# Folding the gate weights into the output projection: gate logits from an extended Wo and a per-pair x product, with the gate setup moved into the prologue

A Trainium2 kernel in raw Bass, reviewed for correctness before it was run.

## The reference

~~~python
import numpy as np
import jax
import jax.numpy as jnp
def _softmax(x, axis=-1):
    return jax.nn.softmax(x, axis=axis)
def _gelu(x):
    return jax.nn.gelu(x, approximate=True)
def _silu(x):
    return jax.nn.silu(x)
def _sigmoid(x):
    return jax.nn.sigmoid(x)
def _layernorm(x, axis=-1, eps=1e-05):
    m = jnp.mean(x, axis=axis, keepdims=True)
    v = jnp.var(x, axis=axis, keepdims=True)
    return (x - m) / jnp.sqrt(v + eps)
def _scatter_add(tgt, idx, src, axis=0):
    return tgt.at[idx].add(src)
def _segment_sum(src, seg, n):
    return jax.ops.segment_sum(src, seg, n)
kernel_name = 'mk_seq_postln_d1_jaxref_r8_02c4b4'
def setup_inputs(seed: int=0):
    np.random.seed(seed)
    _w = jnp.asarray
    def _L0_attn_setup():
        import jax, jax.numpy as jnp
        import numpy as np
        DIM = 128
        HEADS = 16
        DIM_HEAD = DIM // HEADS
        LATENT = DIM // 4
        SCALE = DIM_HEAD ** (-0.5)
        key = jax.random.key(seed)
        ks = jax.random.split(key, 8)
        B, S = (2, 256)
        init = lambda k, shape, fan_in: jax.random.normal(k, shape, jnp.float32) * fan_in ** (-0.5)
        return {'x': jax.random.normal(ks[0], (B, S, DIM), jnp.float32), 'Wq': init(ks[1], (DIM, DIM), DIM), 'bq': jnp.zeros((DIM,), jnp.float32), 'Wl': init(ks[2], (DIM, LATENT), DIM), 'bl': jnp.zeros((LATENT,), jnp.float32), 'Wk': init(ks[3], (LATENT, DIM), LATENT), 'bk': jnp.zeros((DIM,), jnp.float32), 'Wv': init(ks[4], (LATENT, DIM), LATENT), 'bv': jnp.zeros((DIM,), jnp.float32), 'Wo': init(ks[5], (DIM, DIM), DIM), 'bo': jnp.zeros((DIM,), jnp.float32)}
    _L0_attn_in = _L0_attn_setup()
    def _L0_ffn_setup():
        import jax, jax.numpy as jnp
        import numpy as np
        B, L, H, E, FF, C = (4, 256, 128, 8, 512, 2)
        key = jax.random.key(seed)
        ks = jax.random.split(key, 6)
        s = 0.02
        return {'x': jax.random.normal(ks[0], (B, L, H), dtype=jnp.float32), 'Wg': jax.random.normal(ks[1], (H, E), dtype=jnp.float32) * s, 'W1': jax.random.normal(ks[2], (E, H, FF), dtype=jnp.float32) * s, 'b1': jnp.zeros((E, FF), dtype=jnp.float32), 'W2': jax.random.normal(ks[3], (E, FF, H), dtype=jnp.float32) * s, 'b2': jnp.zeros((E, H), dtype=jnp.float32)}
    _L0_ffn_in = _L0_ffn_setup()
    _d = {'L0_attn_x': _L0_attn_in['x'], 'L0_attn_Wq': _L0_attn_in['Wq'], 'L0_attn_bq': _L0_attn_in['bq'], 'L0_attn_Wl': _L0_attn_in['Wl'], 'L0_attn_bl': _L0_attn_in['bl'], 'L0_attn_Wk': _L0_attn_in['Wk'], 'L0_attn_bk': _L0_attn_in['bk'], 'L0_attn_Wv': _L0_attn_in['Wv'], 'L0_attn_bv': _L0_attn_in['bv'], 'L0_attn_Wo': _L0_attn_in['Wo'], 'L0_attn_bo': _L0_attn_in['bo'], 'L0_ffn_Wg': _L0_ffn_in['Wg'], 'L0_ffn_W1': _L0_ffn_in['W1'], 'L0_ffn_b1': _L0_ffn_in['b1'], 'L0_ffn_W2': _L0_ffn_in['W2'], 'L0_ffn_b2': _L0_ffn_in['b2']}
    _x0 = _d['L0_attn_x']
    _d['L0_attn_x'] = jax.random.normal(jax.random.fold_in(jax.random.key(seed), 1), (16, 256, 128), dtype=_x0.dtype)
    del _x0
    return _d
def reference(L0_attn_x, L0_attn_Wq, L0_attn_bq, L0_attn_Wl, L0_attn_bl, L0_attn_Wk, L0_attn_bk, L0_attn_Wv, L0_attn_bv, L0_attn_Wo, L0_attn_bo, L0_ffn_Wg, L0_ffn_W1, L0_ffn_b1, L0_ffn_W2, L0_ffn_b2):
    def _L0_attn_ref(x, Wq, bq, Wl, bl, Wk, bk, Wv, bv, Wo, bo):
        import jax, jax.numpy as jnp
        import numpy as np
        DIM = 128
        HEADS = 16
        DIM_HEAD = DIM // HEADS
        LATENT = DIM // 4
        SCALE = DIM_HEAD ** (-0.5)
        B, S, D = x.shape
        H, Dh = (HEADS, DIM_HEAD)
        q = (x @ Wq + bq).reshape(B, S, H, Dh)
        latent = x @ Wl + bl
        k = (latent @ Wk + bk).reshape(B, S, H, Dh)
        v = (latent @ Wv + bv).reshape(B, S, H, Dh)
        scores = jnp.einsum('bihd,bjhd->bhij', q, k) * SCALE
        attn = jax.nn.softmax(scores, axis=-1)
        out = jnp.einsum('bhij,bjhd->bihd', attn, v).reshape(B, S, D)
        out = out @ Wo + bo
        return out
    def _L0_ffn_ref(x, Wg, W1, b1, W2, b2):
        import jax, jax.numpy as jnp
        import numpy as np
        B, L, H, E, FF, C = (4, 256, 128, 8, 512, 2)
        b, l, h = x.shape
        e = Wg.shape[1]
        n = b * l
        k = min(max(int(n * C / e), 1), n)
        xt = x.reshape(n, h)
        S = jax.nn.sigmoid(xt @ Wg).T
        G, I = jax.lax.top_k(S, k)
        ex = xt[I]
        hid = jax.nn.gelu(jnp.einsum('ekh,ehf->ekf', ex, W1) + b1[:, None, :], approximate=False)
        out = (jnp.einsum('ekf,efh->ekh', hid, W2) + b2[:, None, :]) * G[..., None]
        new_x = jnp.zeros_like(xt).at[I.reshape(-1)].add(out.reshape(-1, h))
        return new_x.reshape(b, l, h)
    x = L0_attn_x
    x = _layernorm(x + _L0_attn_ref(x, L0_attn_Wq, L0_attn_bq, L0_attn_Wl, L0_attn_bl, L0_attn_Wk, L0_attn_bk, L0_attn_Wv, L0_attn_bv, L0_attn_Wo, L0_attn_bo), axis=-1)
    x = _layernorm(x + _L0_ffn_ref(x, L0_ffn_Wg, L0_ffn_W1, L0_ffn_b1, L0_ffn_W2, L0_ffn_b2), axis=-1)
    return x
_drawn_inputs = setup_inputs
def setup_inputs(seed=0):
    import zlib
    import numpy as np
    out = dict(_drawn_inputs(seed))
    spreads = {'L0_attn_bq': (0.0, 0.436),
     'L0_attn_bl': (0.0, 0.1),
     'L0_attn_bk': (0.0, 0.8),
     'L0_attn_bv': (0.0, 0.1),
     'L0_attn_bo': (0.0, 0.1),
     'L0_ffn_b1': (0.0, 0.427),
     'L0_ffn_b2': (0.0, 0.1)}
    factors = {}
    for name, (base, spread) in spreads.items():
        noise = np.random.default_rng([zlib.crc32(name.encode()), seed]).standard_normal(out[name].shape)
        drawn = base * np.exp(spread * noise) if base else spread * noise
        out[name] = jnp.asarray(drawn.astype(out[name].dtype))
    for name, factor in factors.items():
        out[name] = (out[name] * factor).astype(out[name].dtype)
    return out
~~~

## The kernel before

This version passed the check below.

Parts that the change does not touch are left out, as marked.

~~~python
from contextlib import ExitStack
import concourse.bass as bass
from concourse import mybir
P = 128
ALU = mybir.AluOpType
ACT = mybir.ActivationFunctionType
AX = mybir.AxisListType.X
F32 = mybir.dt.float32
F32R = mybir.dt.float32r
BF16 = mybir.dt.bfloat16
F16 = mybir.dt.float16
I32 = mybir.dt.int32
U32 = mybir.dt.uint32
BATCHES, SEQ, D = 16, 256, 128
HEADS, DH, LATENT = 16, 8, 32
EXPERTS, FF = 8, 512
TOKENS = BATCHES * SEQ
CAPACITY = TOKENS * 2 // EXPERTS
TILES = TOKENS // P
PAIRS = BATCHES // 2
NPART = TILES * EXPERTS
SCALE = DH ** -0.5
EPS = 1e-5
NR = NG = 4
TERMS = 3
GATED = D + EXPERTS
CHUNKS = CAPACITY // P
SEARCH_STEPS = 12
FBLK = FF // P
SPARSE = EXPERTS - 1
DENSE = SPARSE
WINDOW = 3
SEARCH_UNITS, PRODUCT_UNITS = 3, (8, 6)
GROUPS = [(0, 2), (2, SPARSE - 2)]
HOT_TILES = [16, 4]
HOT_PARTS = [TILES // tiles for tiles in HOT_TILES]
EARLY_TURN = (1, 6)
BLOCKS = [[(0, 2)], [(2, 4), (6, SPARSE - 6)]]
TURN_CHUNK = 3
ID_BASE = TOKENS // 2
ALL_HEADS = BATCHES * HEADS
LEAD = 14
AFTER_PV = LEAD + HEADS + 2
PREP_AT = {"xT": -6, "k": -4, "q": -1, "v": 25}
MAX_AT = 5
TAIL_AT = {"norm": 3, "oT": 6, "y": 10, "xcT": 14, "logits": 18}
STATS_AT, RAW_AT, WG_AT = 12, 2, 10
SLOTS, LOAD_X_AT = 3, 4
N_PERMS = 4 * 2
PREP_STEPS = 2 * HEADS
def schedule():
    at = {}
    for p in range(1, PAIRS):
        for job, step in PREP_AT.items():
            at.setdefault(PREP_STEPS * (p - 1) + (step if p > 1 else max(step, 0)), []).append((job, p))
    for m in range(BATCHES * NG):
        at.setdefault(NR * m + MAX_AT, []).append(("max", m))
    for b in range(BATCHES):
        for job, step in TAIL_AT.items():
            at.setdefault(HEADS * b + AFTER_PV + step, []).append((job, b))
    return at
JOBS_AT = schedule()
PROLOGUE = [(job, 0) for job in PREP_AT]
NUMBER = {job: n for n, job in enumerate(PROLOGUE + [job for step in sorted(JOBS_AT) for job in JOBS_AT[step]])}
STEPS = max(JOBS_AT) + 1
class Count:
    def __init__(self):
        self.value = 0
    def next(self):
        self.value += 1
        return self.value
def head_of(r, gg):
    return 2 * NG * (r // 2) + 2 * gg + r % 2
def post_ln_layer(nc, x, Wq, bq, Wl, bl, Wk, bk, Wv, bv, Wo, bo, Wg, W1, b1, W2, b2, out):
    with ExitStack() as ctx:
        def sb(name, shape, dt=F32):
            return ctx.enter_context(nc.sbuf_tensor(name, shape, dt))
        def psum(name, shape):
            return ctx.enter_context(nc.psum_tensor(name, shape, F32))
        def sem(name):
            return ctx.enter_context(nc.semaphore(name))
        q_split = nc.dram_tensor("q_split", [2, NR, 1 + TERMS, DH, NG, 2, SEQ], F32, kind="Internal").ap()
        k_split = nc.dram_tensor("k_split", [2, NR, 1 + TERMS, DH, NG, 2, SEQ], F32, kind="Internal").ap()
        x1_table = nc.dram_tensor("x1_table", [TOKENS, GATED], F32, kind="Internal").ap()
        summed = nc.dram_tensor("summed", [TOKENS, D], F32, kind="Internal").ap()
# ... lines 86 to 88 left out
        ps_pv = banks[:, 7].rearrange("p (r i) -> p r i", r=2)
        ps_up, ps_turn = banks[:, 0:4], banks[:, 4]
        ps_a = ps_job[:, 0]
        ident = sb("ident", [P, P])
        ones = sb("ones", [P, P])
        eps_col, warm = sb("eps_col", [P, 1]), sb("warm", [P, 1])
        wq_nat, wq = sb("wq_nat", [P, P]), sb("wq", [P, P])
        wk_nat, wk = sb("wk_nat", [LATENT, P]), sb("wk", [LATENT, P])
        wl, wv = sb("wl", [P, LATENT]), sb("wv", [LATENT + 1, P])
        wo, wg = sb("wo", [P, P]), sb("wg", [P, EXPERTS])
        bias_rows = sb("bias_rows", [1, 2, P])
        bo_all = sb("bo_all", [P, P])
        bias_perm = sb("bias_perm", [1, 2, P])
        bl_col = sb("bl_col", [LATENT + 1, 1])
        bq_col, bk_col = sb("bq_col", [P, 1]), sb("bk_col", [P, 1])
        b1_rows, b1_cols = sb("b1_rows", [EXPERTS * FBLK, P]), sb("b1_cols", [P, EXPERTS * FBLK])
        b2_all = sb("b2_all", [P, EXPERTS, D])
        wgc = sb("wgc", [P, EXPERTS])
        rows = sb("rows", [P, TILES, GATED])
# ... lines 108 to 119 left out
        row_max = sb("row_max", [P, NG, 2 * NR])
        shift_t = sb("shift_t", [2 * NR, NG, P], F32R)
        probs = sb("probs", [P, 8, 2 * SEQ])
        oT_raw = sb("oT_raw", [P, 2, SEQ])
        den = sb("den", [P, 2 * HEADS])
        o_nat, oT = sb("o_nat", [P, 2, D]), sb("oT", [P, SEQ])
        stats = sb("stats", [P, TILES, 6])
        mean2, gap, square = sb("mean2", [P, TILES]), sb("gap", [P, TILES]), sb("square", [P, TILES])
        neg_mean = sb("neg_mean", [P, TILES])
        xcT = sb("xcT", [P, SEQ])
        xc_all = sb("xc_all", [P, TILES, D])
        var_all, rstd = sb("var_all", [P, TILES]), sb("rstd", [P, TILES])
        logits = sb("logits", [P, TILES, EXPERTS])
        late_in, experts_in = sem("late_in"), sem("experts_in")
        weights_in, consts_set, perm_done = sem("weights_in"), sem("consts_set"), sem("perm_done")
        bias_made, bias_out, warmed = sem("bias_made"), sem("bias_out"), sem("warmed")
        k_half_in = [sem(f"k_half_in{b}") for b in range(2)]
        zeros_set, blocks_out, padding_set = sem("zeros_set"), [sem(f"blocks_out{i}") for i in range(2)], sem("padding_set")
        x_in = [sem(f"x_in{p}") for p in range(PAIRS)]
# ... lines 139 to 145 left out
        k_stored, q_stored = sem("k_stored"), sem("q_stored")
        q_in, k_in = [sem(f"q_in{i}") for i in range(SLOTS)], [sem(f"k_in{i}") for i in range(2)]
        shift_in = [sem(f"shift_in{i}") for i in range(NG)]
        first_full, first_free = sem("first_full"), sem("first_free")
        second_full, exp_done = sem("second_full"), sem("exp_done")
        v_ready, pv_done, o_copied = sem("v_ready"), sem("pv_done"), sem("o_copied")
        den_done, stats_done = sem("den_done"), sem("stats_done")
        indices_set, linked_step = sem("indices_set"), sem("linked_step")
        wg_summed, wg_centred = sem("wg_summed"), sem("wg_centred")
        var_made, means_made = sem("var_made"), sem("means_made")
        lg = sb("lg", [P, TILES, EXPERTS])
        lgT = sb("lgT", [P, 2 * P])
        abs_col, abs_row, bound = sb("abs_col", [P, 1]), sb("abs_row", [1, 1]), sb("bound", [1, 1])
        bound_col = sb("bound_col", [P, 1])
        quarters, widths = sb("quarters", [P, SEARCH_STEPS + 1, 4]), sb("widths", [P, SEARCH_STEPS + 1, 4])
        thr, next_thr = sb("thr", [P, 4]), sb("next_thr", [P, 4])
        counts = sb("counts", [P, 3], BF16)
        above, n_above = sb("above", [P, 3]), sb("n_above", [P, 1])
        lo_hi, bounds = sb("lo_hi", [P, 2, EXPERTS]), sb("bounds", [P, 2, EXPERTS])
# ... lines 165 to 229 left out
        SCATTERED = 16 * CHUNKS
        SPARSE_BLOCKS, DENSE_BLOCKS = 2 * SPARSE, TILES // 4 - WINDOW
# ... lines 232 to 241 left out
        def made(engine, job):
            engine.wait_ge(job_full[NUMBER[job] % 2], NUMBER[job] // 2 + 1)
        def copied_out(engine, job):
            engine.wait_ge(job_free[NUMBER[job] % 2], NUMBER[job] // 2 + 1)
        x_tiled = x.rearrange("b (s p) d -> p (b s) d", p=P)
        summed_rows = summed.rearrange("(t p) d -> p t d", p=P)
        out_rows = out.rearrange("b (s p) d -> p (b s) d", p=P)
        N_WEIGHTS, N_LATE, N_EXPERTS, N_BLOCKS = 8, 3, 2, 3
        BY_DVE = 2
        QT = TILES // 4
        @block.sync
        def _(sp):
            sp.dma_start(rows[:, 0:4, 0:D], x_tiled[:, 0:4]).then_inc(x_in[0], 16)
            for dst, src in ((wl[:], Wl), (bl_col[0:LATENT], bl.unsqueeze(1)), (wk_nat[:], Wk),
                             (wv[LATENT:LATENT + 1], bv.unsqueeze(0))):
                sp.dma_start(dst, src).then_inc(weights_in, 16)
            def write_blocks(ring):
                block_of = lambda split, first, last: split[ring, :, 0, first:last].rearrange("r d g s i -> r (d g s i)")
                sp.dma_start(block_of(q_split, 0, DH), probs[0:NR * 2 * DH, 0:2]).then_inc(blocks_out[ring], 16)
                sp.dma_start(block_of(k_split, 1, DH), probs[0:NR * 2 * (DH - 1), 0:2]).then_inc(blocks_out[ring], 16)
                sp.dma_start(block_of(k_split, 0, 1), probs[0:NR * 2, 2:4]).then_inc(blocks_out[ring], 16)
            sp.wait_ge(zeros_set, 2)
            write_blocks(0)
            sp.dma_start(rows[:, 4:8, 0:D], x_tiled[:, 4:8]).then_inc(x_in[1], 16)
            late_loads = [(bo_all[:], bo.unsqueeze(0).to_broadcast([P, D])), (wo[:], Wo), (wg[:], Wg)]
            assert len(late_loads) == N_LATE
            for dst, src in late_loads:
                sp.dma_start(dst, src).then_inc(late_in, 16)
            def load_shift(m):
                b, r = divmod(m, NR)
                copied_out(sp, ("max", m))
                sp.dma_start(q_stack[32 * r:32 * r + 1, b % SLOTS, r].rearrange("p g i -> p (g i)").bitcast(F32),
                             shift_t[:, r].bitcast(F32)).then_inc(shift_in[r], 16)
            def load_w1(e, side):
# ... lines 276 to 285 left out
            for side in range(2):
                load_w1(side, side)
                load_w2(side, side)
            sp.wait_ge(v_ready, 2 * BATCHES)
            sp.dma_start(dense_w1, W1[DENSE]).then_inc(dense_w_in, 16)
            made(sp, ("v", PAIRS - 1))
            sp.dma_start(dense_w2, W2[DENSE].rearrange("(c f) h -> f c h", f=P)).then_inc(dense_w_in, 16)
            sp.wait_ge(rows_scaled, TILES)
            sp.dma_start(summed.rearrange("(t p) d -> p t d", p=P), rows[:, :, 0:D]).then_inc(sum_out, 16)
            sp.wait_ge(gates_made, 1)
            sp.dma_start(x1_table.rearrange("(t p) d -> p t d", p=P), rows[:]).then_inc(table_out, 16)
            for e in range(2, SPARSE):
                sp.wait_ge(up_full, 8 * (e - 1))
# ... lines 299 to 305 left out
            for q in range(4):
                sp.wait_ge(f_done, (QT - BY_DVE) * (q + 1))
                sp.wait_ge(f_done_too, BY_DVE * (q + 1))
                sp.dma_start(out_rows[:, q * QT:(q + 1) * QT], xc_all[:, q * QT:(q + 1) * QT]).then_inc(f_out, 16)
            sp.wait_ge(f_out, 64)
        @block.gpsimd
        def _(pool):
            g = nc.gpsimd
            g.memset(ident[:], 0.0).then_inc(hi_done, 1)
            pool.wait_ge(hi_done, 1)
            g.affine_select(out=ident[:], in_=ident[:], compare_op=ALU.not_equal, fill=1.0, base=0,
                            pattern=[[-1, P]], channel_multiplier=1).then_inc(consts_set, 1)
            g.memset(ones[:], 1.0).then_inc(consts_set, 1)
            g.memset(eps_col[:], EPS).then_inc(consts_set, 1)
            g.memset(probs[:, 0:2], 0.0).then_inc(zeros_set, 1)
# ... lines 321 to 417 left out
            for part in range(HOT_PARTS[0]):
                ts = slice(part * HOT_TILES[0], (part + 1) * HOT_TILES[0])
                pool.wait_ge(hot_b_made, part + 1)
                ids = token_id[:, ts].unsqueeze(2).unsqueeze(3).to_broadcast([P, HOT_TILES[0], GROUPS[0][1], 32])
                g.tensor_tensor(hot_b[0][:, ts], hot_b[0][:, ts], ids, ALU.mult).then_inc(hot_id_made[0], 1)
            every, halves = range(CHUNKS), (range(CHUNKS // 2), range(CHUNKS // 2, CHUNKS))
            def gather(e, chunks=every):
# ... lines 425 to 432 left out
            def scatter(e, chunks=every):
                if e:
                    pool.wait_ge(scattered[e - 1], SCATTERED)
                for c in chunks:
                    pool.wait_ge(y_made, CHUNKS * e + c + 1)
                    g.indirect_dma_start(summed, bass.IndirectOffsetOnAxis(ap=index[:, e, c:c + 1], axis=0),
                                         y_out[:, e % 2, c], None, compute_op=ALU.add).then_inc(scattered[e], 16)
            pool.wait_ge(found, 1)
            pool.wait_ge(table_out, 16)
# ... lines 442 to 453 left out
            scatter(SPARSE - 2)
            scatter(SPARSE - 1)
        @block.scalar
        def _(act):
            s = nc.scalar
            for dst, src in ((wq_nat[:], Wq), (bias_rows[:, 0], bq.unsqueeze(0)), (bias_rows[:, 1], bk.unsqueeze(0)),
                             (wv[0:LATENT], Wv)):
                act.dma_start(dst, src).then_inc(weights_in, 16)
            def evacuate(job, n):
                if job not in ("xT", "k", "q", "v", "oT", "xcT"):
                    return
                made(act, (job, n))
                bank = bank_of((job, n))
                if job == "xT":
                    ins = s.copy(xT[:], bank)
                elif job in ("k", "q"):
                    full, col, cut_sem = (k_full, bk_col, k_cut) if job == "k" else (q_full, bq_col, q_cut)
                    if n:
                        act.wait_ge(cut_sem, n)
                    ins = s.activation(full, bank, ACT.Identity, bias=col[:, 0:1])
                elif job == "v":
                    if n:
                        act.wait_ge(v_ready, 4 * n)
                    ins = s.copy(v_stage[:].rearrange("p a b -> p (a b)"), bank)
                elif job == "oT":
                    ins = s.copy(oT[:], bank[:, 0:SEQ])
                else:
                    ins = s.copy(xcT[:], bank[:, 0:SEQ])
                ins.then_inc(job_free[NUMBER[(job, n)] % 2], 1)
            act.wait_ge(consts_set, 3)
            s.activation(warm[:], eps_col[:, 0:1], ACT.Exp).then_inc(warmed, 1)
            evacuate("xT", 0)
            act.wait_ge(weights_in, 16 * N_WEIGHTS)
            act.wait_ge(bias_out, 2)
            for job, n in PROLOGUE[1:]:
                evacuate(job, n)
            for step in range(STEPS):
                p, k = divmod(step - LOAD_X_AT, PREP_STEPS)
                if k == 0 and 2 <= p + 2 < PAIRS:
                    act.dma_start(rows[:, 4 * p + 8:4 * p + 12, 0:D], x_tiled[:, 4 * p + 8:4 * p + 12]).then_inc(x_in[p + 2], 16)
                for job, n in JOBS_AT.get(step, []):
                    evacuate(job, n)
# ... lines 496 to 507 left out
                if r == 0 and m >= 2:
                    act.wait_ge(pv_done, m - 1)
                s.activation(probs[:, NR * (m % 2) + r], ps_second[:, head % 2], ACT.Exp, scale=SCALE).then_inc(exp_done, 1)
            act.wait_ge(var_made, 1)
            s.activation(rstd[:], var_all[:], ACT.Sqrt, bias=eps_col[:, 0:1], scale=1.0 / D).then_inc(var_rooted, 1)
            act.wait_ge(lg_made, 1)
            s.activation(rows[:, :, D:GATED], lg[:], ACT.Sigmoid).then_inc(gates_made, 1)
            act.wait_ge(means_made, 1)
            def scale_rows(first, n):
# ... lines 517 to 523 left out
            for i in range(WINDOW):
                act.wait_ge(window_turned, i + 1)
                s.copy(window_x, window_turn).then_inc(window_copied, 1)
                scale_rows(4 + 14 * i, 2)
                for f in range(FBLK):
# ... lines 529 to 532 left out
                act.wait_ge(window_down_full, i + 1)
                s.copy(xc_all[:, 4 * i:4 * i + 4].rearrange("p c d -> p (c d)"), window_down).then_inc(window_kept, 1)
            assert 4 + 14 * WINDOW >= TILES
            for part in range(HOT_PARTS[1]):
                act.wait_ge(hot_b_made, HOT_PARTS[0] + part + 1)
                for t in range(part * HOT_TILES[1], (part + 1) * HOT_TILES[1]):
                    flat = hot_b[1][:, t].rearrange("p e s -> p (e s)")
                    ins = s.activation(flat, flat, ACT.Copy, scale=token_id[:, t:t + 1])
                ins.then_inc(hot_id_made[1], 1)
            def gelu(blk, fs):
                for f in fs:
# ... lines 544 to 548 left out
            def dense(i):
                act.wait_ge(dense_turned, i + 1)
                s.copy(dense_x, dense_bank).then_inc(dense_copied, 1)
                for f in range(FBLK):
                    act.wait_ge(dense_up, FBLK * i + f + 1)
# ... lines 554 to 577 left out
        def _(pe):
            t_ = nc.tensor
            pe.wait_ge(consts_set, 2)
            def run_job(job, n):
# ... lines 582 to 600 left out
                    pe.wait_ge(o_copied, n + 1)
                    for i in range(2):
                        for slot_ in range(2):
                            mm = t_.transpose(bank[:, (2 * i + slot_) * P:(2 * i + slot_ + 1) * P],
                                              oT_raw[:, slot_, i * P:(i + 1) * P], ident[:])
                elif job == "oT":
                    copied_out(pe, ("norm", n))
                    for i in range(2):
                        mm = t_.transpose(bank[:, i * P:(i + 1) * P], o_nat[:, i], ident[:])
                elif job == "y":
                    copied_out(pe, ("oT", n))
                    for i in range(2):
                        o = bank[:, i * D:(i + 1) * D]
                        mm = t_.matmul(o, oT[:, i * P:(i + 1) * P], wo[:], start=True, stop=True)
                elif job == "xcT":
                    copied_out(pe, ("y", n))
                    for i in range(2):
                        mm = t_.transpose(bank[:, i * P:(i + 1) * P], xc_all[:, 2 * n + i], ident[:])
                else:
                    copied_out(pe, ("xcT", n))
                    for i in range(2):
                        mm = t_.matmul(bank[:, i * EXPERTS:(i + 1) * EXPERTS], xcT[:, i * P:(i + 1) * P], wgc[:],
                                       start=True, stop=True)
                mm.then_inc(job_full[NUMBER[(job, n)] % 2], 1)
            def first_pass(u):
                b, head = divmod(u, HEADS)
                r, gg = divmod(head, NG)
                ring, side = b // 2 % 2, b % 2
                if head == 0:
                    if b < 2:
                        pe.wait_ge(k_half_in[b], 16)
                    elif side == 0:
# ... lines 633 to 637 left out
                    mm = t_.matmul(ps_first[:, u % 3, i * SEQ:(i + 1) * SEQ], q_stack[:, b % SLOTS, r, gg, i * P:(i + 1) * P],
                                   k_stack[:, ring, gg, side], start=True, stop=True)
                mm.then_inc(first_full, 1)
            def second_pass(u):
                b, head = divmod(u, HEADS)
                r, gg = divmod(head, NG)
                ring, side = b // 2 % 2, b % 2
                if gg == 0:
                    pe.wait_ge(shift_in[r], 16 * (b + 1))
                if u >= 2:
                    pe.wait_ge(exp_done, u - 1)
                for j in range(2):
                    mm = t_.matmul(ps_second[:, u % 2, j * SEQ:(j + 1) * SEQ], k_stack[:, ring, gg, side, j * P:(j + 1) * P],
                                   q_stack[:, b % SLOTS, r, gg], start=True, stop=True)
                mm.then_inc(second_full, 1)
            def pv(m):
                b, r = divmod(m, NR)
                pe.wait_ge(exp_done, NG * (m + 1))
                if r == 0:
# ... lines 657 to 667 left out
            pe.wait_ge(weights_in, 16 * N_WEIGHTS)
            t_.transpose(ps_second[0:LATENT, 1, 0:P], wl[:], ident[:]).then_inc(wl_turned, 1)
            pe.wait_ge(perm_done, N_PERMS)
            pe.wait_ge(latent_one, 1)
            t_.matmul(ps_pv[:, 0, 0:1], bias_perm[:, 0], ones[0:1, 0:1], start=True, stop=True)
            t_.matmul(ps_pv[:, 0, 1:2], bias_perm[:, 1], ones[0:1, 0:1], start=True, stop=False)
            t_.matmul(ps_pv[:, 0, 1:2], wk[:], bl_col[0:LATENT], start=False, stop=True)
            t_.matmul(ps_pv[:, 0, 2:3], wv[:], bl_col[:], start=True, stop=True).then_inc(bias_made, 1)
            pe.wait_ge(wl_copied, 1)
            t_.matmul(ps_second[:, 0, 0:P], wlT[:], wk[:], start=True, stop=True)
            t_.matmul(ps_second[:, 0, P:2 * P], wlT[:], wv[0:LATENT], start=True, stop=True).then_inc(fused_made, 1)
            pe.wait_ge(fused_copied, 1)
            for job, n in PROLOGUE[1:]:
                run_job(job, n)
            pe.wait_ge(bias_out, 2)
            pe.wait_ge(wo_scaled, 1)
            t_.matmul(ps_pv[:, 1, 0:D], ones[:], wo_bv[:], start=True, stop=True).then_inc(bo_summed, 1)
            for step in range(STEPS):
                for job, n in JOBS_AT.get(step, []):
                    run_job(job, n)
                if step == WG_AT:
                    pe.wait_ge(late_in, 16 * N_LATE)
                    t_.matmul(ps_pv[:, 0, 0:EXPERTS], ones[:], wg[:], start=True, stop=True).then_inc(wg_summed, 1)
                if step < ALL_HEADS:
                    first_pass(step)
                head = step - LEAD
                if 0 <= head < ALL_HEADS:
                    second_pass(head)
                m, r = divmod(head - 2, NR)
                if r == 0 and 1 <= m <= BATCHES * NG:
                    if m == 1:
                        pe.wait_ge(wg_centred, 1)
                    pv(m - 1)
            stepped = Count()
            pe.wait_ge(experts_in, 16 * N_EXPERTS)
            t_.transpose(ps_second[:, 0, 0:EXPERTS * FBLK], b1_rows[:],
                         ident[0:EXPERTS * FBLK, 0:EXPERTS * FBLK]).then_inc(tensor_step, 1)
            pe.wait_ge(lg_made, 1)
            for i in range(2):
                mm = t_.transpose(ps_a[:, i * P:(i + 1) * P], lg[:, 16 * i:16 * i + 16].rearrange("p t e -> p (t e)"),
                                  ident[:])
            mm.then_inc(tensor_step, 1)
            pe.wait_ge(vector_step, stepped.next())
            t_.transpose(ps_pv[0:1, 0, 0:P], abs_col[:], ident[:]).then_inc(tensor_step, 1)
            pe.wait_ge(vector_step, stepped.next())
            t_.matmul(ps_a[:, 0:1], ones[0:1, :], bound[:], start=True, stop=True).then_inc(tensor_step, 1)
            def window_turn_rows(i):
                pe.wait_ge(rows_scaled, 4 * i + 4)
# ... lines 716 to 720 left out
            def window_first(i, f, side):
# ... lines 722 to 725 left out
                if side == 0:
                    if f == 1 and i:
                        pe.wait_ge(window_kept, i)
                    elif f == 3 or i:
                        pe.wait_ge(window_gelu, FBLK * i + 1 if f == 3 else FBLK * i)
                cols = slice(side * SEQ, (side + 1) * SEQ)
                mm = t_.matmul(window_up[f][:, cols], dense_w1[:, f * P:(f + 1) * P], window_x[:, cols], start=True, stop=True)
# ... lines 733 to 742 left out
            FIRST_UNITS, UNITS = 2 * FBLK, 4 * FBLK + 1
# ... lines 744 to 886 left out
        def _(dve):
# ... lines 888 to 897 left out
            dve.wait_ge(wl_turned, 1)
            v.tensor_copy(wlT[:], ps_second[0:LATENT, 1, 0:P]).then_inc(wl_copied, 1)
            dve.wait_ge(bias_made, 1)
            v.tensor_copy(bq_col[:], ps_pv[:, 0, 0:1])
            v.tensor_copy(bk_col[:], ps_pv[:, 0, 1:2]).then_inc(bias_out, 1)
            v.tensor_copy(bv_col[:], ps_pv[:, 0, 2:3]).then_inc(bias_out, 1)
            dve.wait_ge(fused_made, 1)
            v.tensor_copy(fused[:].rearrange("p a b -> p (a b)"), ps_second[:, 0, 0:2 * P]).then_inc(fused_copied, 1)
            dve.wait_ge(bias_out, 2)
            dve.wait_ge(late_in, 16 * N_LATE)
            v.tensor_scalar(wo_bv[:], wo[:], bv_col[:, 0:1], None, ALU.mult).then_inc(wo_scaled, 1)
            dve.wait_ge(bo_summed, 1)
            v.tensor_tensor(bo_all[:], bo_all[:], ps_pv[:, 1, 0:D], ALU.add).then_inc(bo_ready, 1)
            def take_maxima(u):
                m, r = divmod(u, NR)
                dve.wait_ge(first_full, u + 1)
                if r == 0 and m >= NG:
                    made(dve, ("max", m - NG))
                v.tensor_reduce(row_max[:, m % NG, 2 * r:2 * r + 2], ps_first[:, u % 3].rearrange("p (i j) -> p i j", i=2),
                                AX, ALU.max).then_inc(first_free, 1)
            def evacuate(job, n):
                if job not in ("max", "norm", "y", "logits"):
                    return
                made(dve, (job, n))
                bank = bank_of((job, n))
                if job == "max":
                    if n >= NG:
                        dve.wait_ge(shift_in[n % NG], 16 * (n // NG))
                    ins = v.tensor_scalar(shift_t[:, n % NG], bank[0:2 * NR, 0:P], -1.0, None, ALU.mult)
                elif job == "norm":
                    raw = bank.rearrange("p (x c) -> p x c", c=32)[:, :, 0:2 * (DH + 1)].rearrange("p x (h c) -> p x h c", h=2)
                    dens = den[:].rearrange("p (x h) -> p x h", h=2)
                    v.reciprocal(dens.unsqueeze(3), raw[:, :, :, DH:DH + 1]).then_inc(den_done, 1)
                    dve.wait_ge(den_done, n + 1)
                    if n:
                        made(dve, ("oT", n - 1))
                    ins = v.tensor_tensor(o_nat[:].rearrange("p i (y h d) -> p (i y) h d", h=2, d=DH), raw[:, :, :, 0:DH],
                                          dens.unsqueeze(3).to_broadcast([P, 2 * DH, 2, DH]), ALU.mult)
                elif job == "y":
                    dve.wait_ge(rows_biased, n // 2 + 1)
                    ins = v.tensor_tensor(xc_all[:, 2 * n:2 * n + 2], bank[:, 0:2 * D].rearrange("p (i d) -> p i d", i=2),
                                          rows[:, 2 * n:2 * n + 2, 0:D], ALU.add)
                else:
                    ins = v.tensor_copy(logits[:, 2 * n:2 * n + 2], bank[:, 0:2 * EXPERTS].rearrange("p (i e) -> p i e", i=2))
                ins.then_inc(job_free[NUMBER[(job, n)] % 2], 1)
            def take_stats(b):
                copied_out(dve, ("y", b))
                for i in range(2):
                    v.bn_stats(stats[:, 2 * b + i], xc_all[:, 2 * b + i]).then_inc(stats_done, 1)
            sent, linked = Count(), Count()
            for n in range(SEARCH_STEPS + 1):
                for j in range(4):
                    v.memset(quarters[:, n, j:j + 1], 0.5 * j * 0.25 ** n)
            dve.wait_ge(indices_set, 7)
            v.tensor_copy(iota32[:], iota32_i[:])
            v.tensor_copy(token_id[:], token_i[:])
            v.tensor_scalar(part_i[:, 0:1], part_i[:, 0:1], EXPERTS - 1, None, ALU.bitwise_and).then_inc(linked_step, 1)
            dve.wait_ge(linked_step, linked.next())
            v.tensor_scalar(part_i[:, 1:2], part_i[:, 1:2], 3, None, ALU.arith_shift_right).then_inc(linked_step, 1)
            dve.wait_ge(linked_step, linked.next())
            v.tensor_copy(part_f[:], part_i[:]).then_inc(linked_step, 1)
            dve.wait_ge(linked_step, linked.next())
            v.tensor_scalar(same_e[:], col_i[:, 0], part_f[:, 0:1], None, ALU.is_equal).then_inc(linked_step, 1)
            dve.wait_ge(linked_step, linked.next())
            v.tensor_copy(same_eb[:], same_e[:]).then_inc(linked_step, 1)
            dve.wait_ge(linked_step, linked.next())
            v.scalar_tensor_tensor(out=before_b[:], in0=col_i[:, 1], scalar=part_f[:, 1:2], in1=same_e[:],
                                   op0=ALU.is_gt, op1=ALU.mult).then_inc(linked_step, 1)
            dve.wait_ge(linked_step, linked.next())
            for slot_ in range(1, SLOTS):
                v.memset(q_stack[:, slot_].bitcast(F32), 0.0).then_inc(padding_set, 1)
            for step in range(STEPS):
                for job, n in JOBS_AT.get(step, []):
                    evacuate(job, n)
                if step == WG_AT:
                    dve.wait_ge(wg_summed, 1)
                    v.scalar_tensor_tensor(out=wgc[:], in0=ps_pv[:, 0, 0:EXPERTS], scalar=-1.0 / D, in1=wg[:],
                                           op0=ALU.mult, op1=ALU.add).then_inc(wg_centred, 1)
                if step < ALL_HEADS:
                    take_maxima(step)
                b, k = divmod(step - AFTER_PV - STATS_AT, HEADS)
                if k == 0 and 0 <= b < BATCHES:
                    take_stats(b)
            read = Count()
            dve.wait_ge(stats_done, TILES)
            v.tensor_tensor(gap[:].unsqueeze(2), stats[:, :, 1:2], stats[:, :, 4:5], ALU.subtract)
            v.tensor_tensor(var_all[:].unsqueeze(2), stats[:, :, 2:3], stats[:, :, 5:6], ALU.add).then_inc(linked_step, 1)
            dve.wait_ge(linked_step, linked.next())
            v.scalar_tensor_tensor(out=square[:], in0=gap[:], scalar=D / 4, in1=gap[:], op0=ALU.mult,
                                   op1=ALU.mult).then_inc(linked_step, 1)
            dve.wait_ge(linked_step, linked.next())
            v.tensor_tensor(var_all[:], var_all[:], square[:], ALU.add).then_inc(var_made, 1)
            v.tensor_tensor(mean2[:].unsqueeze(2), stats[:, :, 1:2], stats[:, :, 4:5], ALU.add).then_inc(linked_step, 1)
            dve.wait_ge(linked_step, linked.next())
            dve.wait_ge(var_rooted, 1)
            v.reciprocal(rstd[:], rstd[:]).then_inc(rstd_made, 1)
            dve.wait_ge(rstd_made, 1)
            v.scalar_tensor_tensor(out=neg_mean[:], in0=mean2[:], scalar=-0.5, in1=rstd[:], op0=ALU.mult,
                                   op1=ALU.mult).then_inc(means_made, 1)
            v.tensor_tensor(lg[:], logits[:], rstd[:].unsqueeze(2).to_broadcast([P, TILES, EXPERTS]),
                            ALU.mult).then_inc(lg_made, 1)
            dve.wait_ge(lg_made, 1)
            dve.wait_ge(tensor_step, read.next())
            v.tensor_copy(b1_cols[:], ps_second[:, 0, 0:EXPERTS * FBLK]).then_inc(b1_out, 1)
            dve.wait_ge(tensor_step, read.next())
            v.tensor_copy(lgT[:], ps_a[:, 0:2 * P]).then_inc(linked_step, 1)
            dve.wait_ge(linked_step, linked.next())
            v.tensor_reduce(abs_col[:], lgT[:], AX, ALU.max, apply_absolute_value=True).then_inc(vector_step, 1)
            dve.wait_ge(vector_step, sent.next())
            dve.wait_ge(tensor_step, read.next())
            v.tensor_reduce(abs_row[:], ps_pv[0:1, 0, 0:P], AX, ALU.max).then_inc(linked_step, 1)
            dve.wait_ge(linked_step, linked.next())
            v.tensor_scalar(bound[:].bitcast(I32), abs_row[:].bitcast(I32), 0x7F800000, None,
                            ALU.bitwise_and).then_inc(linked_step, 1)
            dve.wait_ge(linked_step, linked.next())
            v.tensor_scalar(bound[:], bound[:], 2.0, 2.0 ** -100, ALU.mult, ALU.max).then_inc(vector_step, 1)
            dve.wait_ge(vector_step, sent.next())
            dve.wait_ge(tensor_step, read.next())
            v.tensor_copy(bound_col[:], ps_a[:, 0:1]).then_inc(linked_step, 1)
            dve.wait_ge(linked_step, linked.next())
            v.tensor_scalar(widths[:], quarters[:], bound_col[:, 0:1], None, ALU.mult).then_inc(linked_step, 1)
            dve.wait_ge(linked_step, linked.next())
            v.tensor_scalar(thr[:], widths[:, 0], bound_col[:, 0:1], None, ALU.subtract).then_inc(linked_step, 1)
            dve.wait_ge(linked_step, linked.next())
            for n in range(SEARCH_STEPS):
# ... lines 1023 to 1030 left out
                v.scalar_tensor_tensor(out=thr[:], in0=widths[:, n, 1:2].to_broadcast([P, 4]), scalar=n_above[:, 0:1],
                                       in1=next_thr[:], op0=ALU.mult, op1=ALU.add).then_inc(linked_step, 1)
                dve.wait_ge(linked_step, linked.next())
            v.scalar_tensor_tensor(out=hi_col[:], in0=widths[:, SEARCH_STEPS, 1:2], scalar=4.0, in1=thr[:, 0:1],
                                   op0=ALU.mult, op1=ALU.add).then_inc(linked_step, 1)
            dve.wait_ge(linked_step, linked.next())
            v.tensor_scalar(lo_hi[:, 0], ident[:, 0:EXPERTS], thr[:, 0:1], None, ALU.mult).then_inc(linked_step, 1)
# ... lines 1038 to 1196 left out
_INS = ['L0_attn_x', 'L0_attn_Wq', 'L0_attn_bq', 'L0_attn_Wl', 'L0_attn_bl', 'L0_attn_Wk', 'L0_attn_bk',
        'L0_attn_Wv', 'L0_attn_bv', 'L0_attn_Wo', 'L0_attn_bo', 'L0_ffn_Wg', 'L0_ffn_W1', 'L0_ffn_b1',
        'L0_ffn_W2', 'L0_ffn_b2']
def kernel(**inputs):
# ... lines 1201 to 1206 left out
    for name in _INS:
        a = _np.ascontiguousarray(inputs[name])
        arrays[f"in_{name}"] = a
        args.append(nc.dram_tensor(f"in_{name}", a.shape, _mybir.dt.from_np(a.dtype), kind="ExternalInput").ap())
    out = nc.dram_tensor("out", (BATCHES, SEQ, D), F32, kind="ExternalOutput").ap()
# ... lines 1212 to 1214 left out
~~~

## The change

The gate logits are linear in the pre-norm row, so the two tail jobs that transposed each row and multiplied it by the centred gate weights are removed. The prologue builds `wo_g = [Wo | Wo·wgc]` and `bo_g = bo·wgc`. A new prep job `xg` computes `x·wgc` from the already transposed `xT`, and the `y` job yields both the projection and its gate part in one matmul per tile. This saves PE transposes, ScalarE copies and job-bank turns in every batch.

~~~diff
--- before.py
+++ after.py
@@ -40,12 +40,12 @@
 ID_BASE = TOKENS // 2
 ALL_HEADS = BATCHES * HEADS
 LEAD = 14
 AFTER_PV = LEAD + HEADS + 2
-PREP_AT = {"xT": -6, "k": -4, "q": -1, "v": 25}
+PREP_AT = {"xT": -6, "k": -4, "q": -1, "v": 25, "xg": 18}
 MAX_AT = 5
-TAIL_AT = {"norm": 3, "oT": 6, "y": 10, "xcT": 14, "logits": 18}
-STATS_AT, RAW_AT, WG_AT = 12, 2, 10
+TAIL_AT = {"norm": 3, "oT": 6, "y": 10}
+STATS_AT, RAW_AT = 12, 2
 SLOTS, LOAD_X_AT = 3, 4
 N_PERMS = 4 * 2
 PREP_STEPS = 2 * HEADS
 def schedule():
@@ -61,9 +61,9 @@
     return at
 JOBS_AT = schedule()
 PROLOGUE = [(job, 0) for job in PREP_AT]
 NUMBER = {job: n for n, job in enumerate(PROLOGUE + [job for step in sorted(JOBS_AT) for job in JOBS_AT[step]])}
-STEPS = max(JOBS_AT) + 1
+STEPS = AFTER_PV + HEADS * (BATCHES - 1) + STATS_AT + 1
 class Count:
     def __init__(self):
         self.value = 0
     def next(self):
@@ -94,9 +94,10 @@
         eps_col, warm = sb("eps_col", [P, 1]), sb("warm", [P, 1])
         wq_nat, wq = sb("wq_nat", [P, P]), sb("wq", [P, P])
         wk_nat, wk = sb("wk_nat", [LATENT, P]), sb("wk", [LATENT, P])
         wl, wv = sb("wl", [P, LATENT]), sb("wv", [LATENT + 1, P])
-        wo, wg = sb("wo", [P, P]), sb("wg", [P, EXPERTS])
+        wo_g, wg = sb("wo_g", [P, D + EXPERTS]), sb("wg", [P, EXPERTS])
+        wo, bo_g = wo_g[:, 0:D], sb("bo_g", [P, EXPERTS])
         bias_rows = sb("bias_rows", [1, 2, P])
         bo_all = sb("bo_all", [P, P])
         bias_perm = sb("bias_perm", [1, 2, P])
         bl_col = sb("bl_col", [LATENT + 1, 1])
@@ -125,9 +126,9 @@
         o_nat, oT = sb("o_nat", [P, 2, D]), sb("oT", [P, SEQ])
         stats = sb("stats", [P, TILES, 6])
         mean2, gap, square = sb("mean2", [P, TILES]), sb("gap", [P, TILES]), sb("square", [P, TILES])
         neg_mean = sb("neg_mean", [P, TILES])
-        xcT = sb("xcT", [P, SEQ])
+        turned_w = sb("turned_w", [P, 2, P])
         xc_all = sb("xc_all", [P, TILES, D])
         var_all, rstd = sb("var_all", [P, TILES]), sb("rstd", [P, TILES])
         logits = sb("logits", [P, TILES, EXPERTS])
         late_in, experts_in = sem("late_in"), sem("experts_in")
@@ -151,8 +152,9 @@
         v_ready, pv_done, o_copied = sem("v_ready"), sem("pv_done"), sem("o_copied")
         den_done, stats_done = sem("den_done"), sem("stats_done")
         indices_set, linked_step = sem("indices_set"), sem("linked_step")
         wg_summed, wg_centred = sem("wg_summed"), sem("wg_centred")
+        w_turned, w_copied, g_made, g_kept = sem("w_turned"), sem("w_copied"), sem("g_made"), sem("g_kept")
         var_made, means_made = sem("var_made"), sem("means_made")
         lg = sb("lg", [P, TILES, EXPERTS])
         lgT = sb("lgT", [P, 2 * P])
         abs_col, abs_row, bound = sb("abs_col", [P, 1]), sb("abs_row", [1, 1]), sb("bound", [1, 1])
@@ -262,9 +264,9 @@
                 sp.dma_start(block_of(k_split, 0, 1), probs[0:NR * 2, 2:4]).then_inc(blocks_out[ring], 16)
             sp.wait_ge(zeros_set, 2)
             write_blocks(0)
             sp.dma_start(rows[:, 4:8, 0:D], x_tiled[:, 4:8]).then_inc(x_in[1], 16)
-            late_loads = [(bo_all[:], bo.unsqueeze(0).to_broadcast([P, D])), (wo[:], Wo), (wg[:], Wg)]
+            late_loads = [(bo_all[:], bo.unsqueeze(0).to_broadcast([P, D])), (wo, Wo), (wg[:], Wg)]
             assert len(late_loads) == N_LATE
             for dst, src in late_loads:
                 sp.dma_start(dst, src).then_inc(late_in, 16)
             def load_shift(m):
@@ -459,9 +461,9 @@
             for dst, src in ((wq_nat[:], Wq), (bias_rows[:, 0], bq.unsqueeze(0)), (bias_rows[:, 1], bk.unsqueeze(0)),
                              (wv[0:LATENT], Wv)):
                 act.dma_start(dst, src).then_inc(weights_in, 16)
             def evacuate(job, n):
-                if job not in ("xT", "k", "q", "v", "oT", "xcT"):
+                if job not in ("xT", "k", "q", "v", "oT"):
                     return
                 made(act, (job, n))
                 bank = bank_of((job, n))
                 if job == "xT":
@@ -474,12 +476,10 @@
                 elif job == "v":
                     if n:
                         act.wait_ge(v_ready, 4 * n)
                     ins = s.copy(v_stage[:].rearrange("p a b -> p (a b)"), bank)
-                elif job == "oT":
+                else:
                     ins = s.copy(oT[:], bank[:, 0:SEQ])
-                else:
-                    ins = s.copy(xcT[:], bank[:, 0:SEQ])
                 ins.then_inc(job_free[NUMBER[(job, n)] % 2], 1)
             act.wait_ge(consts_set, 3)
             s.activation(warm[:], eps_col[:, 0:1], ACT.Exp).then_inc(warmed, 1)
             evacuate("xT", 0)
@@ -606,22 +606,17 @@
                 elif job == "oT":
                     copied_out(pe, ("norm", n))
                     for i in range(2):
                         mm = t_.transpose(bank[:, i * P:(i + 1) * P], o_nat[:, i], ident[:])
-                elif job == "y":
+                elif job == "xg":
+                    for c in range(4):
+                        mm = t_.matmul(bank[:, c * EXPERTS:(c + 1) * EXPERTS], xT[:, c * P:(c + 1) * P], wgc[:],
+                                       start=True, stop=True)
+                else:
                     copied_out(pe, ("oT", n))
                     for i in range(2):
-                        o = bank[:, i * D:(i + 1) * D]
-                        mm = t_.matmul(o, oT[:, i * P:(i + 1) * P], wo[:], start=True, stop=True)
-                elif job == "xcT":
-                    copied_out(pe, ("y", n))
-                    for i in range(2):
-                        mm = t_.transpose(bank[:, i * P:(i + 1) * P], xc_all[:, 2 * n + i], ident[:])
-                else:
-                    copied_out(pe, ("xcT", n))
-                    for i in range(2):
-                        mm = t_.matmul(bank[:, i * EXPERTS:(i + 1) * EXPERTS], xcT[:, i * P:(i + 1) * P], wgc[:],
-                                       start=True, stop=True)
+                        o = bank[:, i * GATED:(i + 1) * GATED]
+                        mm = t_.matmul(o, oT[:, i * P:(i + 1) * P], wo_g[:], start=True, stop=True)
                 mm.then_inc(job_full[NUMBER[(job, n)] % 2], 1)
             def first_pass(u):
                 b, head = divmod(u, HEADS)
                 r, gg = divmod(head, NG)
@@ -643,8 +638,10 @@
                 r, gg = divmod(head, NG)
                 ring, side = b // 2 % 2, b % 2
                 if gg == 0:
                     pe.wait_ge(shift_in[r], 16 * (b + 1))
+                if u == 0:
+                    pe.wait_ge(g_kept, 1)
                 if u >= 2:
                     pe.wait_ge(exp_done, u - 1)
                 for j in range(2):
                     mm = t_.matmul(ps_second[:, u % 2, j * SEQ:(j + 1) * SEQ], k_stack[:, ring, gg, side, j * P:(j + 1) * P],
@@ -676,28 +673,33 @@
             pe.wait_ge(wl_copied, 1)
             t_.matmul(ps_second[:, 0, 0:P], wlT[:], wk[:], start=True, stop=True)
             t_.matmul(ps_second[:, 0, P:2 * P], wlT[:], wv[0:LATENT], start=True, stop=True).then_inc(fused_made, 1)
             pe.wait_ge(fused_copied, 1)
-            for job, n in PROLOGUE[1:]:
+            for job, n in PROLOGUE[1:-1]:
                 run_job(job, n)
             pe.wait_ge(bias_out, 2)
             pe.wait_ge(wo_scaled, 1)
             t_.matmul(ps_pv[:, 1, 0:D], ones[:], wo_bv[:], start=True, stop=True).then_inc(bo_summed, 1)
+            t_.matmul(ps_pv[:, 0, 0:EXPERTS], ones[:], wg[:], start=True, stop=True).then_inc(wg_summed, 1)
+            t_.transpose(ps_second[:, 0, 0:P], wo, ident[:])
+            pe.wait_ge(bo_ready, 1)
+            t_.transpose(ps_second[:, 0, P:2 * P], bo_all[:], ident[:]).then_inc(w_turned, 1)
+            pe.wait_ge(wg_centred, 1)
+            run_job("xg", 0)
+            pe.wait_ge(w_copied, 1)
+            for i in range(2):
+                mm = t_.matmul(ps_second[:, 1, i * EXPERTS:(i + 1) * EXPERTS], turned_w[:, i], wgc[:], start=True, stop=True)
+            mm.then_inc(g_made, 1)
             for step in range(STEPS):
                 for job, n in JOBS_AT.get(step, []):
                     run_job(job, n)
-                if step == WG_AT:
-                    pe.wait_ge(late_in, 16 * N_LATE)
-                    t_.matmul(ps_pv[:, 0, 0:EXPERTS], ones[:], wg[:], start=True, stop=True).then_inc(wg_summed, 1)
                 if step < ALL_HEADS:
                     first_pass(step)
                 head = step - LEAD
                 if 0 <= head < ALL_HEADS:
                     second_pass(head)
                 m, r = divmod(head - 2, NR)
                 if r == 0 and 1 <= m <= BATCHES * NG:
-                    if m == 1:
-                        pe.wait_ge(wg_centred, 1)
                     pv(m - 1)
             stepped = Count()
             pe.wait_ge(experts_in, 16 * N_EXPERTS)
             t_.transpose(ps_second[:, 0, 0:EXPERTS * FBLK], b1_rows[:],
@@ -904,9 +906,9 @@
             dve.wait_ge(fused_made, 1)
             v.tensor_copy(fused[:].rearrange("p a b -> p (a b)"), ps_second[:, 0, 0:2 * P]).then_inc(fused_copied, 1)
             dve.wait_ge(bias_out, 2)
             dve.wait_ge(late_in, 16 * N_LATE)
-            v.tensor_scalar(wo_bv[:], wo[:], bv_col[:, 0:1], None, ALU.mult).then_inc(wo_scaled, 1)
+            v.tensor_scalar(wo_bv[:], wo, bv_col[:, 0:1], None, ALU.mult).then_inc(wo_scaled, 1)
             dve.wait_ge(bo_summed, 1)
             v.tensor_tensor(bo_all[:], bo_all[:], ps_pv[:, 1, 0:D], ALU.add).then_inc(bo_ready, 1)
             def take_maxima(u):
                 m, r = divmod(u, NR)
@@ -915,9 +917,9 @@
                     made(dve, ("max", m - NG))
                 v.tensor_reduce(row_max[:, m % NG, 2 * r:2 * r + 2], ps_first[:, u % 3].rearrange("p (i j) -> p i j", i=2),
                                 AX, ALU.max).then_inc(first_free, 1)
             def evacuate(job, n):
-                if job not in ("max", "norm", "y", "logits"):
+                if job not in ("max", "norm", "y", "xg"):
                     return
                 made(dve, (job, n))
                 bank = bank_of((job, n))
                 if job == "max":
@@ -934,17 +936,30 @@
                     ins = v.tensor_tensor(o_nat[:].rearrange("p i (y h d) -> p (i y) h d", h=2, d=DH), raw[:, :, :, 0:DH],
                                           dens.unsqueeze(3).to_broadcast([P, 2 * DH, 2, DH]), ALU.mult)
                 elif job == "y":
                     dve.wait_ge(rows_biased, n // 2 + 1)
-                    ins = v.tensor_tensor(xc_all[:, 2 * n:2 * n + 2], bank[:, 0:2 * D].rearrange("p (i d) -> p i d", i=2),
-                                          rows[:, 2 * n:2 * n + 2, 0:D], ALU.add)
+                    copied_out(dve, ("xg", n // 2))
+                    both = bank[:, 0:2 * GATED].rearrange("p (i d) -> p i d", i=2)
+                    v.tensor_tensor(xc_all[:, 2 * n:2 * n + 2], both[:, :, 0:D], rows[:, 2 * n:2 * n + 2, 0:D], ALU.add)
+                    ins = v.tensor_tensor(logits[:, 2 * n:2 * n + 2], both[:, :, D:GATED], logits[:, 2 * n:2 * n + 2], ALU.add)
                 else:
-                    ins = v.tensor_copy(logits[:, 2 * n:2 * n + 2], bank[:, 0:2 * EXPERTS].rearrange("p (i e) -> p i e", i=2))
+                    ins = v.tensor_tensor(logits[:, 4 * n:4 * n + 4], bank[:, 0:4 * EXPERTS].rearrange("p (c e) -> p c e", c=4),
+                                          bo_g[:].unsqueeze(1).to_broadcast([P, 4, EXPERTS]), ALU.add)
                 ins.then_inc(job_free[NUMBER[(job, n)] % 2], 1)
             def take_stats(b):
                 copied_out(dve, ("y", b))
                 for i in range(2):
                     v.bn_stats(stats[:, 2 * b + i], xc_all[:, 2 * b + i]).then_inc(stats_done, 1)
+            dve.wait_ge(wg_summed, 1)
+            v.scalar_tensor_tensor(out=wgc[:], in0=ps_pv[:, 0, 0:EXPERTS], scalar=-1.0 / D, in1=wg[:],
+                                   op0=ALU.mult, op1=ALU.add).then_inc(wg_centred, 1)
+            dve.wait_ge(w_turned, 1)
+            v.tensor_copy(turned_w[:].rearrange("p a b -> p (a b)"), ps_second[:, 0, 0:2 * P]).then_inc(w_copied, 1)
+            dve.wait_ge(g_made, 1)
+            v.tensor_copy(wo_g[:, D:GATED], ps_second[:, 1, 0:EXPERTS])
+            v.tensor_copy(bo_g[:], ps_second[:, 1, EXPERTS:2 * EXPERTS]).then_inc(g_kept, 1)
+            dve.wait_ge(g_kept, 1)
+            evacuate("xg", 0)
             sent, linked = Count(), Count()
             for n in range(SEARCH_STEPS + 1):
                 for j in range(4):
                     v.memset(quarters[:, n, j:j + 1], 0.5 * j * 0.25 ** n)
@@ -968,12 +983,8 @@
                 v.memset(q_stack[:, slot_].bitcast(F32), 0.0).then_inc(padding_set, 1)
             for step in range(STEPS):
                 for job, n in JOBS_AT.get(step, []):
                     evacuate(job, n)
-                if step == WG_AT:
-                    dve.wait_ge(wg_summed, 1)
-                    v.scalar_tensor_tensor(out=wgc[:], in0=ps_pv[:, 0, 0:EXPERTS], scalar=-1.0 / D, in1=wg[:],
-                                           op0=ALU.mult, op1=ALU.add).then_inc(wg_centred, 1)
                 if step < ALL_HEADS:
                     take_maxima(step)
                 b, k = divmod(step - AFTER_PV - STATS_AT, HEADS)
                 if k == 0 and 0 <= b < BATCHES:
~~~

## The check

The check is the build for the chip, then a run in the instruction-level simulator with its race detector on. The run must end, and the outputs must be finite and agree with the reference within bounds. The ways it can end:

A. it passes
B. a data race: two accesses to the same memory (SBUF, PSUM or DRAM) that nothing orders, a PSUM bank conflict among them
C. a semaphore race: a wait that different increments can meet, or an increment or clear that is not ordered with a wait and can change what the wait sees
D. deadlock or hang: instructions wait on each other for ever, whether the build finds the cycle, the simulator stops, or the run times out
E. NaN or inf turns up in an output or on the way
F. wrong values: finite, but they differ from the reference by more than the check allows
G. a read of memory that was never written or still holds another tile's data, or an access out of bounds
H. the build refuses the kernel: no space, an operand or instruction that the hardware rules do not allow, or a check of the builder such as low-precision accumulation
I. the chip stops the program with an error

## The review, before the run

**Algebra.** `wgc` is Wg with its column means removed, so `xc·wgc = x·wgc + o·(Wo·wgc) + bo·wgc`. The transposes put Wo and `bo_all` the right way round for `turned_w[:, i]` as stationary operand. `xT` holds the unbiased x, since q, k and v are made from it, so adding `bo_g` once is right. Only fp32 rounding order changes; a top-k flip is possible but unlikely.

**Job numbering.** The prologue now has five jobs. PE runs xT, `PROLOGUE[1:-1]`, then `run_job("xg", 0)`, which is number order. ACT skips `xg` and DVE evacuates it. Every job still gets one `job_full` and one `job_free` increment.

**xT lifetime.** `xg(p)` is at 32(p-1)+18, `v(p)` at +25 and `xT(p+1)` at +26. ACT overwrites xT only after `made(xT, p+1)`, which PE signals after both readers. For p=1, xT falls at step 0, after prologue `xg(0)`. SP's `made(sp, ("v", PAIRS - 1))` also follows `xg(7)`.

**logits.** `xg` writes four tiles. `y` waits `copied_out(dve, ("xg", n // 2))` before adding in place. The later read for `lg` follows `take_stats`, which waits on every y. The first tensor_tensor in `y` carries no increment, but the second follows it on the same engine, a pattern the old bias copies already used.

**STEPS.** 32+240+12+1 = 285. The last `take_stats` is at step 284 and the last y at 282, so both are covered.

**wo_g, bo_g, wgc.** `g_kept` follows both copies. PE waits on it in `second_pass(0)` at step 14, before the first y at 42. DVE waits on it before `evacuate("xg", 0)`. PE waits `wg_centred` before using wgc. The wo and wg loads are ordered through DVE's `late_in` wait and `wo_scaled`.

**ps_second.** Half 0 is read before `w_copied`, half 1 before `g_kept`. The halves are separate banks, and `second_pass(0)` waits for both reads.

**Shapes.** y writes 2·136 = 272 columns, inside one 512-column bank. Extra SBUF is about 64 bytes per partition, and four semaphores are added.

**Deadlock.** In the prologue each PE wait (`bo_ready`, `wg_centred`, `w_copied`) is met by DVE work that needs only earlier PE work. No cycle.

**Least trusted: bank 7 in the prologue.** `ps_pv = banks[:, 7].rearrange("p (r i) -> p r i", r=2)` makes `ps_pv[:, 0]` and `ps_pv[:, 1]` two halves of one 2 KiB bank. PE now issues, with no wait between them:

- `t_.matmul(ps_pv[:, 1, 0:D], ones[:], wo_bv[:], ...).then_inc(bo_summed, 1)`
- `t_.matmul(ps_pv[:, 0, 0:EXPERTS], ones[:], wg[:], ...).then_inc(wg_summed, 1)`

DVE waits only for `bo_summed`, then reads `ps_pv[:, 1, 0:D]` on all 128 partitions into `bo_all`. Nothing orders that read against the second matmul's write to columns 0 to 7. PE's `pe.wait_ge(bo_ready, 1)` comes two instructions too late.

The bytes are disjoint (columns 256–383 against 0–7), but bank and quadrants are the same. The Trainium skill's page "PSUM — Partial Sum Buffer" says two engines in one bank and quadrant collide even at different columns, and that the hardware does not arbitrate.

The old code was ordered here. The wg matmul ran at step 10, after `first_pass` had waited on `first_free` from maxima that DVE takes after the bo_all add. Moving it up lost that edge. Putting the `bo_ready` wait before the wg matmul would restore it.

The remaining doubt is whether the detector judges by bank or only by bytes.

A 0.24, B 0.64, C 0.02, D 0.03, E 0.01, F 0.02, G 0.01, H 0.02, I 0.01

Forecast: B

## The result

The version failed with a data race.

~~~text
PsumBankConflict: PSUM bank conflict (core 0): DVE READ(banks) and the earlier PE WRITE(banks) both use PSUM bank 7, partitions 0-31, and nothing orders them: the earlier instruction is PE instruction #19 and engine DVE is only synchronized with PE instructions through #18. Two engines may not access one 2048-byte PSUM bank within the same 32-partition quadrant at the same time, reads included and whether or not their bytes overlap (here partitions 0-127 on PE and 0-127 on DVE): the bank is one single-ported RAM per partition and the hardware does not arbitrate. On trn2 the NEFF runs to completion and NRT reports TRAINIUM_NC_ERROR_TYPE_PSUM_COLLISION (NRT_EXEC_COMPLETED_WITH_ERR, code 1004), a colliding read can return corrupted data and a colliding Activation or DVE write is mostly dropped; measured for every pairing of a PE write, an Activation read or write and a DVE read or write in one block, clean across quadrants and across banks. Order the two with a semaphore wait, or put them on different banks. (neuron-cc's scheduler fences such pairs, in a pass concourse does not run; Tile serializes the accesses to each PSUM bank.)
Prior Instruction I-2165 :  PE Matmult out=[dt.float32@banks_set+3584:[[4096, 128], [1, 8]]] in=[dt.float32@wg_set:[[8, 128], [1, 8]], dt.float32@ones_set:[[128, 128], [1, 128]]] start_tensor_calc=True stop_tensor_calc=True tile_size=(128, 128) tile_position=(0, 0)  update:S[wg_summed]++1
Current Instruction I-5918 : DVE TensorTensor wait:S[bo_summed]>=1 out=[dt.float32@bo_all_set:[[128, 128], [1, 128]]] in=[dt.float32@bo_all_set:[[128, 128], [1, 128]], dt.float32@banks_set+3840:[[4096, 128], [1, 128]]] op=AluOpType.add  update:S[bo_ready]++1
~~~

## The repair

A later version passed the same check. Against the failing version:

~~~diff
--- before.py
+++ after.py
@@ -673,19 +673,19 @@
             pe.wait_ge(wl_copied, 1)
             t_.matmul(ps_second[:, 0, 0:P], wlT[:], wk[:], start=True, stop=True)
             t_.matmul(ps_second[:, 0, P:2 * P], wlT[:], wv[0:LATENT], start=True, stop=True).then_inc(fused_made, 1)
             pe.wait_ge(fused_copied, 1)
             for job, n in PROLOGUE[1:-1]:
                 run_job(job, n)
             pe.wait_ge(bias_out, 2)
             pe.wait_ge(wo_scaled, 1)
             t_.matmul(ps_pv[:, 1, 0:D], ones[:], wo_bv[:], start=True, stop=True).then_inc(bo_summed, 1)
-            t_.matmul(ps_pv[:, 0, 0:EXPERTS], ones[:], wg[:], start=True, stop=True).then_inc(wg_summed, 1)
+            t_.matmul(ps_second[:, 1, 0:EXPERTS], ones[:], wg[:], start=True, stop=True).then_inc(wg_summed, 1)
             t_.transpose(ps_second[:, 0, 0:P], wo, ident[:])
             pe.wait_ge(bo_ready, 1)
             t_.transpose(ps_second[:, 0, P:2 * P], bo_all[:], ident[:]).then_inc(w_turned, 1)
             pe.wait_ge(wg_centred, 1)
             run_job("xg", 0)
             pe.wait_ge(w_copied, 1)
             for i in range(2):
                 mm = t_.matmul(ps_second[:, 1, i * EXPERTS:(i + 1) * EXPERTS], turned_w[:, i], wgc[:], start=True, stop=True)
             mm.then_inc(g_made, 1)
@@ -944,19 +944,19 @@
                 else:
                     ins = v.tensor_tensor(logits[:, 4 * n:4 * n + 4], bank[:, 0:4 * EXPERTS].rearrange("p (c e) -> p c e", c=4),
                                           bo_g[:].unsqueeze(1).to_broadcast([P, 4, EXPERTS]), ALU.add)
                 ins.then_inc(job_free[NUMBER[(job, n)] % 2], 1)
             def take_stats(b):
                 copied_out(dve, ("y", b))
                 for i in range(2):
                     v.bn_stats(stats[:, 2 * b + i], xc_all[:, 2 * b + i]).then_inc(stats_done, 1)
             dve.wait_ge(wg_summed, 1)
-            v.scalar_tensor_tensor(out=wgc[:], in0=ps_pv[:, 0, 0:EXPERTS], scalar=-1.0 / D, in1=wg[:],
+            v.scalar_tensor_tensor(out=wgc[:], in0=ps_second[:, 1, 0:EXPERTS], scalar=-1.0 / D, in1=wg[:],
                                    op0=ALU.mult, op1=ALU.add).then_inc(wg_centred, 1)
             dve.wait_ge(w_turned, 1)
             v.tensor_copy(turned_w[:].rearrange("p a b -> p (a b)"), ps_second[:, 0, 0:2 * P]).then_inc(w_copied, 1)
             dve.wait_ge(g_made, 1)
             v.tensor_copy(wo_g[:, D:GATED], ps_second[:, 1, 0:EXPERTS])
             v.tensor_copy(bo_g[:], ps_second[:, 1, EXPERTS:2 * EXPERTS]).then_inc(g_kept, 1)
             dve.wait_ge(g_kept, 1)
             evacuate("xg", 0)
             sent, linked = Count(), Count()
~~~

## Which parts matter

Each of these was run through the same check:

- only the part of the repair at lines 682 to 682 (from `t_.matmul(ps_pv[:, 0, 0:EXPERTS], ones[:], wg[:], start=True, stop=Tru`) of the failing version: read memory that it had not written, or went out of bounds ("RuntimeError: Attempt to read data for psum tensor banks (id: 1) accessed memory that's partially uninitialized")
- only the part of the repair at lines 953 to 953 (from `v.scalar_tensor_tensor(out=wgc[:], in0=ps_pv[:, 0, 0:EXPERTS], scalar=`) of the failing version: failed with a data race, as before

## Why

The fault is in the order of two adjacent matmuls that the change made neighbours in the PE prologue.

`t_.matmul(ps_pv[:, 1, 0:D], ones[:], wo_bv[:], start=True, stop=True).then_inc(bo_summed, 1)`

`t_.matmul(ps_pv[:, 0, 0:EXPERTS], ones[:], wg[:], start=True, stop=True).then_inc(wg_summed, 1)`

`ps_pv` is `banks[:, 7]` split into two halves along the columns. `ps_pv[:, 0]` and `ps_pv[:, 1]` therefore lie in one 2 KiB bank. The tool's addresses say the same: 3584 is 7 × 512, the start of bank 7, and 3840 is 256 columns later.

On the DVE side, `dve.wait_ge(bo_summed, 1)` is followed by the add that reads `ps_pv[:, 1, 0:D]` into `bo_all`. That wait covers PE only up to the first of the two matmuls. The second one, which writes columns 0 to 7 of bank 7, is the next PE instruction, and PE issues it without waiting for DVE. The tool's #19 against "only synchronized with PE instructions through #18" is this gap of one instruction.

PE does wait on `bo_ready`, which DVE raises with that add. The wait stands after the wg matmul and after the transpose of `wo`, so it orders nothing for the wg matmul. The bytes do not overlap, but both accesses cover partitions 0 to 127 of one bank, and the rule is per bank and 32-partition quadrant.

Before the change, the wg matmul ran at `WG_AT` = 10 inside the step loop, and that version passed. The waits that ordered it there are in lines left out, so which one did so is not shown.

The repair moves the wg sum to `ps_second[:, 1, 0:EXPERTS]`, on the writing side (PE) and on the reading side (the DVE op that makes `wgc`). While DVE reads bank 7, PE now writes elsewhere.

The new place is ordered as well. Its earlier user, the transpose of `wl`, was copied out before `wl_copied`. Its next user, the pair of matmuls ending in `g_made`, comes after `pe.wait_ge(wg_centred, 1)`, which DVE raises with the op that reads the sum. This cures the fault: no unordered sharing is left at this place, and the full repair passed.

Both lines are needed. With only the PE line changed, DVE still reads `ps_pv[:, 0, 0:EXPERTS]`. Of those eight columns the shown code had written only 0, 1 and 2, in the bias matmuls. The run stopped on "partially uninitialized" memory, which fits. With only the DVE line changed, PE still writes bank 7 and the race stays as before.

A different repair would put `pe.wait_ge(bo_ready, 1)` in front of the wg matmul and leave it in bank 7. Past `wo_scaled`, which PE has already waited for, DVE waits only for `bo_summed` before it raises `bo_ready`, so no cycle arises. This was not run.

The folded algebra, the `xg` job, the in-place `logits` and the new `STEPS` are not part of the race. The repair leaves them as they were and passes.

## On a chip

It can do harm on a chip: the Trainium skill's page "PSUM — Partial Sum Buffer" reports that a PE write and a VectorE read in one bank and quadrant at the same time raise `PSUM_COLLISION` (status 1004) even at disjoint columns, and that colliding reads mostly return wrong data. Here the read feeds `bo_all` and from it `bo_g`. Whether the eight-column matmul and the add would overlap in time on a given run is not shown.

## The review in hindsight

The review was right, and it named the pair of instructions that the tool names. The deciding step was reading `ps_pv` as "two halves of one 2 KiB bank" and then asking what `bo_summed` covers. It saw that the wait stops one matmul short, and that `pe.wait_ge(bo_ready, 1)` "comes two instructions too late".

Disjoint columns did not reassure it. Its stated doubt, whether the detector judges by bank or only by bytes, is settled by the message: "whether or not their bytes overlap".

One flaw is real but small. It stated as fact that the old wg matmul was ordered because `first_pass` "had waited on `first_free`". That wait is in lines left out. `first_free` is raised by `take_maxima`, so the account is plausible, but only the passing of the earlier version shows that some order existed.

## What to carry to other kernels

When a PE write is moved earlier, list every other engine's pending read or write in the same PSUM bank, not only of the same columns, and find the wait that holds the write back. A semaphore raised by one matmul says nothing about the next matmul in the queue. Two scratch results that different engines touch at once belong in different banks or different 32-partition quadrants, and when one is moved, the writer and the reader must move together.
